# Loading of edge features and source indices split from the digit loads and run one group ahead, in the sync queue of a two-layer GNN kernel

A Trainium2 kernel in raw Bass, reviewed for correctness before it was run.

## The reference

~~~python
import numpy as np
import jax
import jax.numpy as jnp
def _softmax(x, axis=-1):
    return jax.nn.softmax(x, axis=axis)
def _gelu(x):
    return jax.nn.gelu(x, approximate=True)
def _silu(x):
    return jax.nn.silu(x)
def _sigmoid(x):
    return jax.nn.sigmoid(x)
def _layernorm(x, axis=-1, eps=1e-05):
    m = jnp.mean(x, axis=axis, keepdims=True)
    v = jnp.var(x, axis=axis, keepdims=True)
    return (x - m) / jnp.sqrt(v + eps)
def _scatter_add(tgt, idx, src, axis=0):
    return tgt.at[idx].add(src)
def _segment_sum(src, seg, n):
    return jax.ops.segment_sum(src, seg, n)
kernel_name = 'mk_gnn_resnorm_d2_gnn_r8_8b49ae'
def setup_inputs(seed: int=0):
    np.random.seed(seed)
    _w = jnp.asarray
    def _rec_inputs():
        import jax
        import jax.numpy as jnp
        _gk = jax.random.key(seed)
        x = -0.000202 + 1 * jax.random.normal(jax.random.fold_in(_gk, 1), (12500, 64), jnp.float32)
        src = jax.random.randint(jax.random.fold_in(_gk, 2), (400000,), 0, 12500, jnp.int32)
        dst = jnp.minimum((12500 * jax.random.uniform(jax.random.fold_in(_gk, 3), (400000,)) ** 2.0).astype(jnp.int32), 99999)
        _o = jnp.argsort(dst, stable=True)
        src = src[_o]
        dst = dst[_o]
        edge_attr_32 = -8.62073e-06 + 0.999901 * jax.random.normal(jax.random.fold_in(_gk, 11), (400000, 32), jnp.float32)
        return (x, src, dst, edge_attr_32)
    x, src, dst, edge_attr_32 = _rec_inputs()
    def _L0_gnn_setup():
        import jax, jax.numpy as jnp
        import numpy as np
        N_NODES = 12500
        N_EDGES = 125000
        NODE_DIM = 64
        EDGE_DIM = 32
        EPS = 1e-05
        SLOPE = 0.1
        def _mlp2(v, W1, b1, W2, b2):
            h = jax.nn.leaky_relu(v @ W1 + b1, negative_slope=SLOPE)
            return h @ W2 + b2
        key = jax.random.key(seed)
        ks = jax.random.split(key, 8)
        s = 0.05
        return {'x': jax.random.normal(ks[0], (N_NODES, NODE_DIM), dtype=jnp.float32), 'edge_attr': jax.random.normal(ks[1], (N_EDGES, EDGE_DIM), dtype=jnp.float32), 'W1n': jax.random.normal(ks[2], (NODE_DIM, 2 * NODE_DIM), dtype=jnp.float32) * s, 'b1n': jnp.zeros((2 * NODE_DIM,), dtype=jnp.float32), 'W2n': jax.random.normal(ks[3], (2 * NODE_DIM, NODE_DIM), dtype=jnp.float32) * s, 'b2n': jnp.zeros((NODE_DIM,), dtype=jnp.float32), 'W1e': jax.random.normal(ks[4], (EDGE_DIM, NODE_DIM), dtype=jnp.float32) * s, 'b1e': jnp.zeros((NODE_DIM,), dtype=jnp.float32), 'W2e': jax.random.normal(ks[5], (NODE_DIM, NODE_DIM), dtype=jnp.float32) * s, 'b2e': jnp.zeros((NODE_DIM,), dtype=jnp.float32), 'res_w': jnp.ones((1,), dtype=jnp.float32), 'dp_scale': jnp.ones((1,), dtype=jnp.float32), 'gamma': jnp.ones((NODE_DIM,), dtype=jnp.float32), 'beta': jnp.zeros((NODE_DIM,), dtype=jnp.float32), 'edge_index': jax.random.randint(ks[6], (2, N_EDGES), 0, N_NODES, dtype=jnp.int64) if jax.config.jax_enable_x64 else jax.random.randint(ks[6], (2, N_EDGES), 0, N_NODES, dtype=jnp.int32)}
    _L0_gnn_all = _L0_gnn_setup()
    _L0_gnn_in = {k: v for k, v in _L0_gnn_all.items() if k in ('W1n', 'b1n', 'W2n', 'b2n', 'W1e', 'b1e', 'W2e', 'b2e', 'res_w', 'dp_scale', 'gamma', 'beta')}
    del _L0_gnn_all
    def _L1_gnn_setup():
        import jax, jax.numpy as jnp
        import numpy as np
        N = 8192
        E = 131072
        K = 2
        key = jax.random.key(seed)
        k1, k2, k3, k4 = jax.random.split(key, 4)
        x = jax.random.normal(k1, (N, 64), dtype=jnp.float32)
        edge_index = jax.random.randint(k2, (2, E), 0, N, dtype=jnp.int64)
        W = jax.random.normal(k3, (64, 64), dtype=jnp.float32) * (1.0 / np.sqrt(64))
        b = jax.random.normal(k4, (64,), dtype=jnp.float32) * 0.01
        return {'x': x, 'edge_index': edge_index, 'W': W, 'b': b}
    _L1_gnn_all = _L1_gnn_setup()
    _L1_gnn_in = {k: v for k, v in _L1_gnn_all.items() if k in ('W', 'b')}
    del _L1_gnn_all
    return {'x': x, 'src': src, 'dst': dst, 'edge_attr_32': edge_attr_32, 'L0_gnn_W1n': _L0_gnn_in['W1n'], 'L0_gnn_b1n': _L0_gnn_in['b1n'], 'L0_gnn_W2n': _L0_gnn_in['W2n'], 'L0_gnn_b2n': _L0_gnn_in['b2n'], 'L0_gnn_W1e': _L0_gnn_in['W1e'], 'L0_gnn_b1e': _L0_gnn_in['b1e'], 'L0_gnn_W2e': _L0_gnn_in['W2e'], 'L0_gnn_b2e': _L0_gnn_in['b2e'], 'L0_gnn_res_w': _L0_gnn_in['res_w'], 'L0_gnn_dp_scale': _L0_gnn_in['dp_scale'], 'L0_gnn_gamma': _L0_gnn_in['gamma'], 'L0_gnn_beta': _L0_gnn_in['beta'], 'L1_gnn_W': _L1_gnn_in['W'], 'L1_gnn_b': _L1_gnn_in['b']}
def reference(x, src, dst, edge_attr_32, L0_gnn_W1n, L0_gnn_b1n, L0_gnn_W2n, L0_gnn_b2n, L0_gnn_W1e, L0_gnn_b1e, L0_gnn_W2e, L0_gnn_b2e, L0_gnn_res_w, L0_gnn_dp_scale, L0_gnn_gamma, L0_gnn_beta, L1_gnn_W, L1_gnn_b):
    import jax
    import jax.numpy as jnp
    def _L0_gnn_ref(x, edge_attr, W1n, b1n, W2n, b2n, W1e, b1e, W2e, b2e, res_w, dp_scale, gamma, beta, edge_index):
        import jax, jax.numpy as jnp
        import numpy as np
        N_NODES = 12500
        N_EDGES = 125000
        NODE_DIM = 64
        EDGE_DIM = 32
        EPS = 1e-05
        SLOPE = 0.1
        def _mlp2(v, W1, b1, W2, b2):
            h = jax.nn.leaky_relu(v @ W1 + b1, negative_slope=SLOPE)
            return h @ W2 + b2
        num_nodes = x.shape[0]
        x_t = _mlp2(x, W1n, b1n, W2n, b2n)
        e_t = _mlp2(edge_attr, W1e, b1e, W2e, b2e)
        src, dst = (edge_index[0], edge_index[1])
        msgs = x_t[src] * e_t * dp_scale
        aggregated = jax.ops.segment_sum(msgs, dst, num_segments=num_nodes)
        out = x + aggregated * res_w
        mu = jnp.mean(out, axis=-1, keepdims=True)
        var = jnp.mean(jnp.square(out - mu), axis=-1, keepdims=True)
        return (out - mu) * jax.lax.rsqrt(var + EPS) * gamma + beta
    def _L1_gnn_ref(x, edge_index, W, b):
        import jax, jax.numpy as jnp
        import numpy as np
        N = 8192
        E = 131072
        K = 2
        n = x.shape[0]
        loops = jnp.arange(n, dtype=edge_index.dtype)
        row = jnp.concatenate([edge_index[0], loops])
        col = jnp.concatenate([edge_index[1], loops])
        deg = jax.ops.segment_sum(jnp.ones_like(col, dtype=x.dtype), col, num_segments=n)
        deg_inv_sqrt = jnp.where(deg > 0, jax.lax.rsqrt(jnp.maximum(deg, 1e-12)), 0.0).astype(x.dtype)
        edge_weight = deg_inv_sqrt[row] * deg_inv_sqrt[col]
        h = x
        for _ in range(K):
            msgs = edge_weight[:, None] * h[col]
            h = jax.ops.segment_sum(msgs, row, num_segments=n)
        out = h @ W.T + b
        return out
    edge_index = jnp.stack([src, dst])
    x = _layernorm(x + _L0_gnn_ref(x, edge_attr_32, L0_gnn_W1n, L0_gnn_b1n, L0_gnn_W2n, L0_gnn_b2n, L0_gnn_W1e, L0_gnn_b1e, L0_gnn_W2e, L0_gnn_b2e, L0_gnn_res_w, L0_gnn_dp_scale, L0_gnn_gamma, L0_gnn_beta, edge_index), axis=-1)
    x = _layernorm(x + _L1_gnn_ref(x, edge_index, L1_gnn_W, L1_gnn_b), axis=-1)
    return x
_drawn_inputs = setup_inputs
def setup_inputs(seed=0):
    import zlib
    import numpy as np
    out = dict(_drawn_inputs(seed))
    spreads = {'L0_gnn_b1n': (0.0, 0.1),
     'L0_gnn_b2n': (0.0, 0.1),
     'L0_gnn_b1e': (0.0, 0.1),
     'L0_gnn_b2e': (0.0, 0.1),
     'L0_gnn_gamma': (1.0, 0.2),
     'L0_gnn_beta': (0.0, 0.1)}
    factors = {'L1_gnn_b': 4.86}
    for name, (base, spread) in spreads.items():
        noise = np.random.default_rng([zlib.crc32(name.encode()), seed]).standard_normal(out[name].shape)
        drawn = base * np.exp(spread * noise) if base else spread * noise
        out[name] = jnp.asarray(drawn.astype(out[name].dtype))
    for name, factor in factors.items():
        out[name] = (out[name] * factor).astype(out[name].dtype)
    return out
~~~

## The kernel before

This version passed the check below.

Parts that the change does not touch are left out, as marked.

~~~python
import concourse.bass as bass
from concourse import mybir
from contextlib import ExitStack
def gnn_two_layers(nc, x, src, dst, src_t, dst_t, edge_attr, W1n, b1n, W2n, b2n, W1e, b1e, W2e, b2e,
                   res_w, dp_scale, gamma, beta, W, b, out):
    f32, i32, bf16, u8 = mybir.dt.float32, mybir.dt.int32, mybir.dt.bfloat16, mybir.dt.uint8
    ALU, ACT, AX = mybir.AluOpType, mybir.ActivationFunctionType, mybir.AxisListType
    P = 128
    N, D = x.shape
    E, DE = src.shape[0], W1e.shape[0]
    HN = W1n.shape[1]
    EPS = 1e-5
    SLOPE = 0.1
    K = 25
    GE = K * P
    G = E // GE
    assert G * GE == E and HN == P and D == 64 and DE == 32
    B = -(-N // P)
    NL = N - (B - 1) * P
    IDS = 3 * D // 2
    R = IDS + 2
    PW = D + 2
    Q = 4
    S = -(-K // Q)
    W_OF = [min(Q, K - Q * s) for s in range(S)]
    BIAS = 2 * S
    BP = B
    NP = B // 2
    T = E // P
    assert B % 2 == 0 and NP % 2 == 1 and T == G * K and B * P <= 1 << 14
    assert S == 7 and G % 2 == 1 and B < 128
    RB = -(-(N + T) // (4 * P)) * 4
    PITCH = 1 << 14
    COLS = B * P
    IG = 7
    BG = B // IG
    RING = 4
    SEGS = [[(0, 48), (48, 80), (80, 100), (100, 112), (112, RB)], [(0, RB)]]
    NS = len(SEGS[0]) - 1
    HEAD = 35
    BETWEEN, FROM = 6, 28
    FILLS = 3
    assert (G - FROM) * BETWEEN <= HEAD * K and NP + FILLS * FROM >= RB + 2 * FILLS
    assert RB == G - 1 and BG * IG == B and BG % 2 == 0 and BG // 2 == 7
    assert all(r % RING == 0 for segs in SEGS for seg in segs for r in seg)
    ctx = ExitStack()
    with ctx:
        def sb(name, shape, dt=f32):
            return ctx.enter_context(nc.sbuf_tensor(name, shape, dt))
        def sem(name):
            return ctx.enter_context(nc.semaphore(name))
        node_rows = nc.dram_tensor("node_rows", [BP * P, D], f32).ap()
        counts = nc.dram_tensor("counts", [RB * P, PITCH], u8).ap()
        hop_parts = nc.dram_tensor("hop_parts", [BP * P, 3 * D], bf16).ap()
        digits = nc.dram_tensor("digits", [12, E], bf16).ap()
        row_ends = nc.dram_tensor("row_ends", [G * P, 1], f32).ap()
        range_dram = nc.dram_tensor("range_dram", [1, P], i32).ap()
        X = sb("X", [P, BP, D])
        PARTS_W = 2 * K * 3 * PW // 2
        TAB_W = (B + 1) * (D + 1)
        WORK_W = 2 * K * D + 2 * S * P
        ROWS_W = 2 * K * D
# ... lines 63 to 68 left out
        HP_W = RB * 3 * D // 2
        hop_in = arena[:, 0:HP_W].bitcast(bf16).rearrange("p (r f) -> p r f", f=3 * D)
        new_parts = arena[:, 0:B * 3 * D // 2].bitcast(bf16).rearrange("p (b t f) -> p b t f", t=3, f=D)
        RAW_W = RING * BG * P // 4
# ... lines 73 to 75 left out
        U = sb("U", [P, BP, D])
        H_all = sb("H", [P, B + 1, D])
        H = H_all[:, 0:B, :]
        cell = sb("cell", [P, T], i32)
        msg = work[:, 0:2 * K * D].rearrange("p (q k f) -> p q k f", q=2, k=K)
        ea = work[:, 2 * K * D:WORK_W].rearrange("p (q s e) -> p q s e", q=2, s=S)
        eaT = sb("eaT", [P, 4, P])
        hidden_v = sb("hidden_v", [P, 16 * P])
        hb = hidden_v[:, 0:8 * P].rearrange("p (a e) -> p a e", a=4)
        hl = hidden_v[:, 8 * P:16 * P].rearrange("p (a e) -> p a e", a=4)
        OH = sb("OH", [P, K, 2 * P], bf16)
        idx = sb("idx", [P, 2, K], i32)
        weight = sb("weight", [P, T], u8)
        X_flat = X[:, :, :].rearrange("p b f -> p (b f)")
        U_flat = U[:, :, :].rearrange("p b f -> p (b f)")
        left = X_flat[0:8, 0:GE // 2].bitcast(bf16)
        right = X_flat[0:8, GE // 2:GE].bitcast(bf16)
        same = [X_flat[:, GE:GE + K * P // 2].bitcast(bf16).rearrange("p (k e) -> p k e", k=K),
                U_flat[:, 4096:4096 + K * P // 2].bitcast(bf16).rearrange("p (k e) -> p k e", k=K)]
        ZW = COLS // 4
        zero_t = X_flat[:, GE + K * P // 2:GE + K * P // 2 + ZW // 4].bitcast(u8)
        assert GE + K * P // 2 + ZW // 4 <= (BP - 1) * D and 4096 + K * P // 2 <= BP * D
        iota_n = sb("iota_n", [P, P])
        iota_2 = sb("iota_2", [P, 2 * P], bf16)
# ... lines 100 to 148 left out
        parts_2 = H_all[:, :, :].rearrange("p b f -> p (b f)")[:, 0:PARTS_W].bitcast(bf16)\
            .rearrange("p (q k t f) -> p q k t f", q=2, k=K, t=3)
        src_g = arena[:, TAB_W + WORK_W:TAB_W + WORK_W + GE].bitcast(i32)
        row_t = tab[:, 0:T].bitcast(i32)
        tile_no = tab[:, GE:GE + T].bitcast(i32)
        whole = work[:, 0:GE].bitcast(i32)
        norms = X_flat[:, 0:GE]
        digit = [H_all[:, :, :].rearrange("p b f -> p (b f)")[:, a * GE // 2:(a + 1) * GE // 2].bitcast(bf16)
                 for a in range(3)]
        DIGIT_ROWS = [r for k in range(4) for r in ([6 + k], [2 + k])] + [[0, 10], [1, 11]]
        N_DIGITS = len(DIGIT_ROWS)
        rng_d = sb("rng_d", [1, 1, P], i32)
        bank = [ctx.enter_context(nc.psum_tensor(f"bank{i}", [P, 512], f32)) for i in range(6)]
        sums = ctx.enter_context(nc.psum_tensor("sums", [P, 2, 512], f32))
        s_turn = {k: sem(f"{k}_turns") for k in ("sync", "gpsimd", "vector", "scalar")}
        s_fill = sem("fills_landed")
        s_const = sem("constants_made")
# ... lines 166 to 182 left out
        s_nst = sem("node_rows_stored")
        s_ea = [sem(f"edge_features_in{q}") for q in range(2)]
        s_idx = [sem(f"src_indices_in{q}") for q in range(2)]
        s_ix6 = [sem(f"dst_indices_in{q}") for q in range(2)]
        s_l1 = sem("edge_layer1_done")
        s_eb = sem("edge_bias_done")
        s_lk = sem("edge_leaky_done")
# ... lines 190 to 206 left out
        s_segs = sem("waits_of_segments_made")
        s_f = sem("digits_of_group_in")
        s_zt = sem("zero_tile_made")
        s_fill0 = sem("counts_zeroed")
        s_gram = sem("edges_compared")
        s_same = sem("equal_edges_marked")
        s_eq = sem("counts_of_group_made")
# ... lines 214 to 224 left out
        s_added2 = sem("banks_added")
        s_rows = [[sem(f"rows_gathered{q}_{s}") for s in range(S)] for q in range(2)]
        s_var = sem("variance_made")
        s_dev = sem("deviation_made")
# ... lines 229 to 251 left out
        block = ctx.enter_context(nc.Block())
        def step(g, s):
            return g * S + s
        def through(n):
            return n + (1 + BIAS)
        def before(g, s):
            return step(g, s) - (1 if s == 0 else 2)
        def before4(g, s):
            return step(g, s) - (4 if s >= 4 else 7 if s == 3 else 3)
        def hidden(s):
            return bank[1 + s % 2]
        def edge_out(s):
            return bank[3 + s % 2]
        def ahead(g, q, s):
            if s < S:
                return g, q, s
            return None if isinstance(g, int) and g == G - 1 else (g + 1, 1 - q, s - S)
        def tiles(s):
            return slice(Q * s, Q * s + W_OF[s])
        def over(e, count, body, apart=0):
            for i in range(apart):
# ... lines 273 to 281 left out
        def group_before(i, g, q):
            return None if isinstance(g, int) and g == 0 else (g - 1, 1 - q)
        def pair_through(j):
            return j + 3
        def block_range(e, g, which):
            both = e.value_load(rng_d[0:1, which, bass.ds(g, 1)], min_val=0, max_val=257 * (B - 1))
            return (e.snap(both & 255, min_val=0, max_val=B - 1),
                    e.snap(both >> 8, min_val=0, max_val=B - 1))
        N_LOADS = 21
        dst_flat = dst_i.rearrange("p g k -> p (g k)")
# ... lines 292 to 313 left out
        def mark_and_add(e, regs, g, q, which, ids, table, width):
            seen, last_blk, last_row = regs
            lo, hi = block_range(e, g, which)
            with e.Fori(lo, hi + 1, 2) as blk:
                n = e.snap(seen)
                blk = a_block(blk)
                e.wait_ge(s_marks[S - 1], n + 1)
                nc.vector.tensor_scalar(local[:, q, :], ids[:, bass.ds(g * K, K)],
                                        block0[:, bass.ds(blk, 1)], None, ALU.subtract)\
                    .then_inc(s_local, 1)
                add_last(e, n, last_blk, last_row, table, width)
                e.wait_ge(s_local, n + 1)
                for s in range(S):
                    e.wait_ge(s_used[s], n + 1)
                    for k in range(Q * s, Q * s + W_OF[s]):
                        i = nc.vector.tensor_scalar(OH[:, k, :], iota_2[:, :], local[:, q, k:k + 1],
                                                    None, ALU.is_equal)
# ... lines 331 to 334 left out
        def add_last(e, n, last_blk, last_row, table, width):
            first = e.snap(last_blk, min_val=0, max_val=B - 1) * width
            row = sums[:, bass.ds(e.snap(last_row, min_val=0, max_val=1), 1), 0:2 * width]
            e.wait_ge(s_used[S - 1], n + 1)
            e.wait_ge(s_added, n + 1)
            part = table[:, bass.ds(first, 2 * width)]
            nc.vector.tensor_tensor(part, part, row.rearrange("p a f -> p (a f)"), ALU.add)\
                .then_inc(s_added, 1)
        def sum_by_node(e, v, regs, g, q, which, parts, width):
# ... lines 344 to 346 left out
            with e.Fori(lo, hi + 1, 2):
                n = e.snap(seen)
                e.wait_ge(s_added, e.snap(free))
                nc.tensor.matmul(sums[:, q, 0:2 * width], ones_b[0:1, :], zeros_b[:, 0:2 * width],
                                 start=True, stop=False)
                for s in range(S):
                    e.wait_ge(s_marks[s], n + 2)
                    for k in range(Q * s, Q * s + W_OF[s]):
                        for half in range(2):
                            for t in range(3):
# ... lines 357 to 366 left out
            nc.tensor.matmul(bank[0][0:1, 511:512], ones_b[0:1, 0:1],
                             zeros_b[:, 0:1], start=True, stop=True).then_inc(v.done, 1)
        def first_row(e, regs):
            e.reg_mov(regs[1], 0)
            e.reg_mov(regs[2], 1)
        def open_sums(e, regs, width):
            for s in range(S - 1):
                e.sem_inc(s_used[s], 1)
            nc.tensor.matmul(sums[:, 1, 0:2 * width], ones_b[0:1, :], zeros_b[:, 0:2 * width],
                             start=True, stop=True).then_inc(s_used[S - 1], 1)
            if regs is not None:
                e.reg_add(regs[0], regs[0], 1)
        def loads_before(h, seg, ig):
            lengths = [(r1 - r0) // RING for r0, r1 in SEGS[h]]
            return h * IG * RB // RING + IG * sum(lengths[:seg]) + ig * lengths[seg]
        def stores_to(a, n):
            return sum(len(DIGIT_ROWS[d]) for d in range(a, n, 3))
        def rounds_before(h, seg, ig):
            return sum(len(SEGS[n]) * IG for n in range(h)) + seg * IG + ig
        def row_of(v, n):
            return v.rearrange("(a n) -> a n", a=1) if n is None else \
                v.rearrange("(a n) -> a n", a=1).to_broadcast([n, v.shape[0]])
        @block.sync
        def _(e):
            e.dma_start(dst_g[0:G, :], dst.rearrange("(g e) -> g e", e=GE)).then_inc(s_dg, 16)
            e.dma_start(src_g[0:G, :], src.rearrange("(g e) -> g e", e=GE)).then_inc(s_gsrc, 16)
            e.dma_start(end_i[0:G, :], dst_t[P - 1:P, :].rearrange("a (g k) -> (a g) k", k=K)).then_inc(s_ends, 16)
            e.dma_start(cell[:, :], src_t).then_inc(s_turned, 16)
            e.dma_start(row_t, dst_t).then_inc(s_turned, 16)
            e.wait_ge(s_wzero, 1)
            e.dma_start(dst_i, dst.rearrange("(g p k) -> p g k", p=P, k=K)).then_inc(s_ids, 16)
            e.dma_start(row_ends.rearrange("(p n) a -> p (n a)", p=P), wT[:, :, :].rearrange("p a f -> p (a f)")
                        [:, 0:G]).then_inc(s_mark0, 16)
            e.wait_ge(s_rngd, 1)
            e.dma_start(range_dram[0:1, 0:G].rearrange("a g -> g a"), rng_i[0:G, 0:1])\
                .then_inc(s_rngst, 16)
            e.wait_ge(s_rngst, 16)
            e.dma_start(rng_d[0:1, 0, 0:G], range_dram[0:1, 0:G]).then_inc(s_rngld[0], 16)
            e.wait_ge(s_zt, 1)
            def zero_counts(n):
                e.dma_start(counts[bass.ds(n * P, P), 0:COLS].rearrange("p (n z) -> p n z", z=ZW),
                            zero_t.unsqueeze(1).to_broadcast([P, COLS // ZW, ZW])).then_inc(s_fill0, 16)
            def load_pair(i, j, q):
                e.wait_ge(s_xT, pair_through(j - 2))
                slot = ea[:, q, 0, :].rearrange("p (b f) -> p b f", b=2)
                if isinstance(j, int) and j == NP - 1:
                    e.dma_start(slot[:, 0, :], x[(B - 2) * P:(B - 1) * P, :]).then_inc(s_xr[q], 16)
                    e.dma_start(slot[0:NL, 1, :], x[(B - 1) * P:N, :]).then_inc(s_xr[q], 16)
                else:
                    e.dma_start(slot, x[bass.ds(j * (2 * P), 2 * P), :]
                                .rearrange("(b p) f -> p b f", p=P)).then_inc(s_xr[q], 16)
                zero_counts(j)
            over(e, NP, load_pair)
            e.wait_ge(s_nc, pair_through(NP - 1))
            e.dma_start(node_rows.rearrange("(b p) f -> p b f", p=P), U[:, :, :]).then_inc(s_nst, 16)
            e.wait_ge(s_endst, 16 * K)
            e.dma_start(ends, row_ends[0:RB * P, :].rearrange("(r p) a -> r (p a)", p=P)).then_inc(s_endld, 16)
            for n in range(N_DIGITS):
                e.wait_ge(s_digit, n + 1)
                for to in DIGIT_ROWS[n]:
                    e.dma_start(digits[to:to + 1, :].rearrange("a (g e) -> (a g) e", e=GE),
                                digit[n % 3][0:G, :]).then_inc(s_digst[n % 3], 16)
            for a in range(3):
                e.wait_ge(s_digst[a], 16 * stores_to(a, N_DIGITS))
            def load_features(i, g, q):
                first = e.snap(g * GE)
                e.wait_ge(s_l1, through(step(g - 2, S - 1)))
                e.dma_start(ea[:, q, :, :].rearrange("p s e -> p (s e)"), edge_attr[bass.ds(g * P, P), :])\
                    .then_inc(s_ea[q], 16)
                if not isinstance(i, int) or i > 0:
                    for s in range(S):
                        e.wait_ge(s_rows[q][s], i * (16 * W_OF[s]))
                        e.sem_inc(s_turn["sync"], 1)
                e.dma_start(idx[:, q, :], src[bass.ds(first, GE)].rearrange("(p k) -> p k", k=K))\
                    .then_inc(s_idx[q], 16)
                e.wait_ge(s_gram, through(step(g - 1, S - 1)))
                e.sem_inc(s_turn["sync"], 1)
                e.dma_start(left[2:8, :], digits[6:12, bass.ds(first, GE)]).then_inc(s_f, 16)
                e.dma_start(right[0:6, :], digits[0:6, bass.ds(first, GE)]).then_inc(s_f, 16)
            e.wait_ge(s_lr, 2)
            def load_and_fill(g):
                load_features(g // 2, g, g % 2)
                for n in range(NP + FILLS * g, min(NP + FILLS * (g + 1), RB)):
                    zero_counts(n)
            for g in range(FROM):
                load_and_fill(g)
            with e.Fori(FROM // 2, G // 2) as i:
                load_features(i, i * 2, 0)
                load_features(i, i * 2 + 1, 1)
            load_features(G // 2, G - 1, 0)
            e.wait_ge(s_fill0, 16 * RB)
            e.wait_ge(s_xz, 1)
            e.dma_start(X[:, 0:B - 1, :],
                        x[0:(B - 1) * P, :].rearrange("(b p) f -> p b f", p=P)).then_inc(s_xld, 16)
            e.dma_start(X[0:NL, B - 1, :], x[(B - 1) * P:N, :]).then_inc(s_xld, 16)
            def load_counts(h, seg, ig):
                r0, r1 = SEGS[h][seg]
                n0 = loads_before(h, seg, ig)
                with e.Fori(0, (r1 - r0) // RING) as n:
                    for a in range(RING):
                        e.wait_ge(s_conv[a], n + (n0 + 1))
                        e.dma_start(raw[:, a, :, :].rearrange("p b n -> p (b n)"),
                                    counts[bass.ds((n * RING + (r0 + a)) * P, P),
                                           ig * BG * P:(ig + 1) * BG * P]).then_inc(s_a[a], 16)
            e.wait_ge(s_segs, 1)
            for h in range(2):
                for seg in range(len(SEGS[h])):
                    if h == 0:
                        for q in range(2):
                            if seg < NS:
                                e.wait_ge(s_put[q], e.value_load(seg_i[0:1, q, seg:seg + 1], min_val=1,
                                                                 max_val=16 * K * ((G + 1) // 2)))
                                e.sem_inc(s_turn["sync"], 1)
                            else:
                                e.wait_ge(s_put[q], 16 * K * ((G + 1 - q) // 2))
                    for ig in range(IG):
                        load_counts(h, seg, ig)
            e.wait_ge(s_fin, 1)
            e.dma_start(out[0:(B - 1) * P, :].rearrange("(b p) f -> p b f", p=P), H[:, 0:B - 1, :])\
                .then_inc(s_out, 16)
            e.dma_start(out[(B - 1) * P:N, :], H[0:NL, B - 1, :]).then_inc(s_out, 16)
            e.wait_ge(s_out, 32)
        @block.gpsimd
        def _(e):
            e.memset(ident[:, :], 0.0).then_inc(s_fill, 1)
            e.memset(upper_f[:, :], 1.0).then_inc(s_fill, 1)
            e.memset(ones_b[:, :], 1.0).then_inc(s_fill, 1)
            e.memset(zeros_b[:, :], 0.0)
            e.memset(ones_ff[:, :], 1.0).then_inc(s_fill, 1)
            small = dict(channel_multiplier=0, allow_small_or_imprecise_dtypes=True)
            e.iota(iota_2[:, :], [[1, 2 * P]], base=0, **small)
            e.iota(block0[:, :], [[P, B + 1]], base=0, **small)
            lanes = dict(allow_small_or_imprecise_dtypes=True)
            e.iota(tile_of[:, :], [[1, K]], base=0, channel_multiplier=K, **lanes)
            e.iota(tile_first[:, :], [[0, 1]], base=0, channel_multiplier=K, **lanes)
            e.iota(row_no[:, :], [[1, P]], base=0, channel_multiplier=P, **lanes)
            e.iota(tile_no, [[1, T]], base=0, channel_multiplier=0)
            e.wait_ge(s_fill, 4)
            e.affine_select(out=ident[:, :], in_=ident[:, :], compare_op=ALU.not_equal, fill=1.0,
                            base=0, pattern=[[-1, P]], channel_multiplier=1)
            e.affine_select(out=upper_f[:, :], in_=upper_f[:, :], compare_op=ALU.is_gt, fill=0.0,
                            base=0, pattern=[[1, P]], channel_multiplier=-1).then_inc(s_const, 1)
            e.wait_ge(s_mark0, 16)
            e.wait_ge(s_endi, 1)
            for k in range(K):
                e.indirect_dma_start(
                    out=row_ends, out_offset=bass.IndirectOffsetOnAxis(ap=end_i[0:G, k:k + 1], axis=0),
                    in_=ones_ff[0:G, 0:1], in_offset=None).then_inc(s_endst, 16)
            def gather_nodes(g):
                q = g % 2
                if g >= 2:
                    e.wait_ge(s_msg, through(step(g - 2, S - 1)))
                e.wait_ge(s_idx[q], (g // 2 + 1) * 16)
                for k in range(K):
                    e.indirect_dma_start(
                        out=rows[:, q, k, :], out_offset=None, in_=node_rows,
                        in_offset=bass.IndirectOffsetOnAxis(ap=idx[:, q, k:k + 1], axis=0),
                    ).then_inc(s_rows[q][k // Q], 16)
            def put_cells(first, last):
                for t in range(first, last):
                    g = t // K
                    q = g % 2
# ... lines 529 to 532 left out
                    e.indirect_dma_start(
                        out=put_to,
                        out_offset=bass.IndirectOffsetOnAxis(ap=cell[:, t:t + 1], axis=0),
                        in_=weight[:, t:t + 1], in_offset=None).then_inc(s_put[q], 16)
            e.wait_ge(s_nst, 16)
            for g in range(G):
                gather_nodes(g)
                if g == FROM:
                    e.wait_ge(s_fill0, 16 * RB)
                if g >= FROM:
                    put_cells(BETWEEN * (g - FROM), BETWEEN * (g - FROM + 1))
            put = BETWEEN * (G - FROM)
            def gather_hop(h):
                e.wait_ge(s_pst, 16 * (h + 1))
                for r in range(RB):
                    e.indirect_dma_start(
                        out=hop_in[:, r, :], out_offset=None, in_=hop_parts,
                        in_offset=bass.IndirectOffsetOnAxis(ap=node_of_row[:, r:r + 1], axis=0),
                    ).then_inc(s_hin[h], 16)
            put_cells(put, HEAD * K)
# ... lines 553 to 556 left out
        def _(e):
# ... lines 558 to 569 left out
            for to, of in loads:
                e.dma_start(to, of).then_inc(s_load, 16)
            e.sem_inc(s_xTs, 2)
            e.sem_inc(s_nb, 2)
            e.wait_ge(s_load, 16 * N_LOADS)
            def node_copies(i, j, q):
# ... lines 576 to 583 left out
            over(e, NP, node_copies)
            e.sem_inc(s_eb, BIAS)
            e.sem_inc(s_same, BIAS)
            for a in (1, 3):
                e.sem_inc(s_conv[a], 1)
            def mark_same(g, q, s):
                w = W_OF[s]
                e.wait_ge(s_gram, through(step(g, s)))
                if s == 0:
                    e.wait_ge(s_eq, g + 1)
# ... lines 594 to 596 left out
            def add_bias(g, s):
                parts, cols = (P, 2 * P) if W_OF[s] == Q else (D, P)
                e.wait_ge(s_l1, through(step(g, s)))
                e.wait_ge(s_lk, through(before4(g, s)))
                nc.scalar.activation(hb[0:parts, s % 4, 0:cols], hidden(s)[0:parts, 0:cols],
                                     ACT.Identity, bias=b1e_c[0:parts, :]).then_inc(s_eb, 1)
            add_bias(0, 0)
            add_bias(0, 1)
            def high_of_step(g, q, s):
                e.wait_ge(s_msg, through(step(g, s)))
                make_high(e, v2, g, q, msg[:, q, tiles(s), 0:D], parts_2[:, q, tiles(s), 0, 0:D],
                          signal=(s == S - 1))
            e.sem_inc(v2.high, 2)
            e.sem_inc(v2.low, 2)
            def edge_copies(i, g, q):
                for s in range(S):
                    if (t := ahead(g, q, s + 2)) is not None:
                        add_bias(t[0], t[2])
                    if s == 1:
                        e.wait_ge(v2.done, g + 1)
                    if s > 0:
                        high_of_step(g, q, s - 1)
                    if s == 3 and (t := group_before(i, g, q)) is not None:
                        make_low(e, v2, t[0], msg[:, t[1], :, 0:D], parts_2[:, t[1]])
                    mark_same(g, q, s)
# ... lines 622 to 651 left out
            last.then_inc(s_wTs, 1)
            e.sem_inc(s_hTs, 2)
            def h2_copies(i, j, q):
                e.wait_ge(s_hT, pair_through(j))
# ... lines 656 to 661 left out
        def _(e):
            regs = [e.alloc_register(f"pe_{name}") for name in ("seen", "free")]
            e.reg_mov(regs[0], 0)
            for s_of, n in ((s_xT, 2), (s_n1, 2), (s_n2, 2), (s_l1, BIAS), (s_l2, BIAS),
                            (s_gram, BIAS), (v2.done, 2), (s_hT, 2), (s_lin, 2),
                            *((f, 1) for f in s_afree)):
                e.sem_inc(s_of, n)
            e.wait_ge(s_const, 1)
            e.wait_ge(s_load, 16 * N_LOADS)
            def node_network(i, j, q):
                e.wait_ge(s_xr[q], (i + 1) * 16 if not (isinstance(j, int) and j == NP - 1) else (i + 2) * 16)
                e.wait_ge(s_xTs, pair_through(j - 2))
                nc.tensor.transpose(bank[0][:, q * P:(q + 1) * P],
                                    ea[:, q, 0, :], ident[:, :]).then_inc(s_xT, 1)
                e.wait_ge(s_xTs, pair_through(j))
                e.wait_ge(s_nb, pair_through(j - 2))
# ... lines 678 to 699 left out
            def compare_edges(g, s):
                w = W_OF[s]
                if s == 0:
                    e.wait_ge(s_f, 32 * (g + 1))
                e.wait_ge(s_same, through(step(g, s) - 1))
                for k in range(w):
                    edges = slice((Q * s + k) * P, (Q * s + k + 1) * P)
                    mm = nc.tensor.matmul(bank[5][:, k * P:(k + 1) * P], left[:, edges], right[:, edges],
                                          start=True, stop=True)
                mm.then_inc(s_gram, 1)
            def layer1(g, q, s):
                e.wait_ge(s_eb, through(before(g, s)))
                o = hidden(s)
                if W_OF[s] == Q:
                    for h in range(2):
                        mm = nc.tensor.matmul(o[:, h * P:(h + 1) * P], w1e[:, h, :], ea[:, q, s, :],
                                              start=True, stop=True)
                else:
                    mm = nc.tensor.matmul(o[0:D, 0:P], w1e[0:DE, 0, 0:D], ea[0:DE, q, s, :],
                                          start=True, stop=True)
                mm.then_inc(s_l1, 1)
            def layer2(g, s):
                w = W_OF[s]
                e.wait_ge(s_lk, through(step(g, s)))
                e.wait_ge(s_msg, through(before(g, s)))
                o = edge_out(s)
                nc.tensor.matmul(o[:, 0:w * D], ones_b[0:3, :],
# ... lines 727 to 736 left out
            e.wait_ge(s_b3, 1)
            e.wait_ge(s_ea[0], 16)
            layer1(0, 0, 0)
            layer1(0, 0, 1)
            def edge_network(i, g, q):
                for s in range(S):
                    if (t := ahead(g, q, s + 2)) is not None:
                        if t[2] == 0:
                            e.wait_ge(s_ea[1 - q], (i + 1 + q) * 16)
                        layer1(*t)
                    layer2(g, s)
                    compare_edges(g, s)
                if (t := group_before(i, g, q)) is not None:
                    e.wait_ge(v2.low, t[0] + 3)
                    sum_by_node(e, v2, regs, *t, 0, parts_2[:, t[1]], D + 1)
# ... lines 752 to 754 left out
            def hop(h, seg, ig):
# ... lines 756 to 762 left out
                with e.Fori(0, (r1 - r0) // RING) as n:
                    for a in range(RING):
                        e.wait_ge(s_conv[a], n + (n0 + 2))
                        moving = hop_in[:, bass.ds(n * RING + (r0 + a), 1), :].rearrange("p a f -> p (a f)")
                        for b in range(BG):
                            o = hop_bank[b // 2][:, b % 2 * 3 * D:(b % 2 + 1) * 3 * D]
# ... lines 769 to 797 left out
        def _(e):
# ... lines 799 to 811 left out
            for s_of, n in ((s_nl, 2), (s_nc, 2), (s_lk, BIAS), (s_msg, BIAS), (s_eq, 2), *((s_conv[a], 1) for a in (0, 2)),
                            (s_h2, 2), (s_res, 2)):
                e.sem_inc(s_of, n)
            for counter in (s_added, *s_marks):
                e.sem_inc(counter, 1)
            nc.vector.memset(zero_t, 0.0).then_inc(s_zt, 1)
            nc.vector.memset(w1e[:, :, :], 0.0)
            nc.vector.memset(w2e[:, :, :], 0.0)
            nc.vector.memset(w1n[:, :, :], 0.0)
            nc.vector.memset(wT[:, :, :], 0.0)
            nc.vector.memset(ea[:, :, 0, :], 0.0).then_inc(s_wzero, 1)
            e.wait_ge(s_dg, 16)
            link(nc.vector.tensor_reduce(rng_f[0:G, 0:1], dst_g[0:G, :], AX.X, ALU.min))
# ... lines 825 to 841 left out
            def node_values(i, j, q):
# ... lines 843 to 846 left out
                e.wait_ge(s_n2, pair_through(j))
                nc.vector.tensor_copy(U[:, bass.ds(j * 2, 2), :],
                                      bank[3 + q][:, 0:2 * D].rearrange("p (b f) -> p b f", f=D))\
                    .then_inc(s_nc, 1)
# ... lines 851 to 861 left out
            for ids in (src_g, dst_g):
                for shift in (True, False):
# ... lines 864 to 870 left out
                    twice = digit[(made[0] - 1) % 3][0:G, :]
                    squares = tab[0:G, 0:GE]
                    link(nc.vector.tensor_tensor(squares, x_now, x_now, ALU.mult))
                    link(nc.vector.tensor_tensor(norms[0:G, :], norms[0:G, :], squares, ALU.add))
            link(nc.vector.tensor_copy(whole[0:G, :], norms[0:G, :]))
            high = tab[0:G, 0:GE].bitcast(i32)
            link(nc.vector.tensor_scalar(high, whole[0:G, :], 0xFF00, None, ALU.bitwise_and))
            keep_digit(lambda o: nc.vector.tensor_copy(o, high))
# ... lines 879 to 906 left out
            nc.vector.memset(parts_2[:, :, :, 0, D:PW], 1.0)
            nc.vector.memset(left, 1.0).then_inc(s_lr, 1)
            nc.vector.memset(right, 1.0).then_inc(s_lr, 1)
            e.wait_ge(s_load, 16 * N_LOADS)
            for part in range(3):
# ... lines 912 to 914 left out
            for part in range(1, 3):
                link(nc.vector.scalar_tensor_tensor(
                    out=b2e_3[:, :], in0=b2e_p[:, part, :], scalar=ident[0:3, part:part + 1],
                    in1=b2e_3[:, :], op0=ALU.mult, op1=ALU.add))
            e.sem_inc(s_b3, 1)
            e.wait_ge(s_ids, 16)
            e.wait_ge(s_rngld[0], 16)
            def leaky(g, s):
                parts, cols = (P, 2 * P) if W_OF[s] == Q else (D, P)
                e.wait_ge(s_eb, through(step(g, s)))
                e.wait_ge(s_l2, through(before4(g, s)))
                nc.vector.scalar_tensor_tensor(
                    out=hl[0:parts, s % 4, 0:cols], in0=hb[0:parts, s % 4, 0:cols], scalar=SLOPE,
                    in1=hb[0:parts, s % 4, 0:cols], op0=ALU.mult, op1=ALU.max).then_inc(s_lk, 1)
            leaky(0, 0)
            def messages(i, g, q):
                def message(s):
                    w = W_OF[s]
                    e.wait_ge(s_l2, through(step(g, s)))
                    e.wait_ge(s_rows[q][s], (i + 1) * (16 * w))
                    nc.vector.tensor_tensor(msg[:, q, tiles(s), 0:D],
                                            edge_out(s)[:, 0:w * D].rearrange("p (k f) -> p k f", f=D),
                                            rows[:, q, tiles(s), :], ALU.mult).then_inc(s_msg, 1)
                e.wait_ge(v2.low, g + 1)
                for s in range(S):
                    if (t := ahead(g, q, s + 1)) is not None:
                        leaky(t[0], t[2])
                    if s > 0:
                        message(s - 1)
                message(S - 1)
                make_rest1(e, v2, g, msg[:, q, :, 0:D], parts_2[:, q])
                if (t := group_before(i, g, q)) is not None:
                    mark_and_add(e, regs, *t, 0, dst_flat, tab, D + 1)
                make_rest2(e, v2, g, msg[:, q, :, 0:D], parts_2[:, q])
                e.wait_ge(s_same, through(step(g, S - 1)))
                with nc.allow_low_precision(reason="a count of at most 128 is exact in a byte"):
                    nc.vector.tensor_reduce(weight[:, bass.ds(g * K, K)], same[q], AX.X, ALU.add).then_inc(s_eq, 1)
            over_groups(e, messages, apart=1)
            mark_and_add(e, regs, G - 1, 0, 0, dst_flat, tab, D + 1)
            add_last(e, e.snap(regs[0]), regs[1], regs[2], tab, D + 1)
            e.wait_ge(s_added, e.snap(regs[0]) + 2)
            wide = [P, B, D]
            e.wait_ge(s_eq, G + 2)
# ... lines 958 to 986 left out
            def make_parts():
# ... lines 988 to 991 left out
                link(nc.vector.tensor_copy(new_parts[:, :, 2, :], H[:, :, :]))
                e.sem_inc(s_parts, 1)
                link(nc.vector.memset(H_all[:, :, :], 0.0))
            def convert_counts(h, seg, ig):
# ... lines 996 to 1026 left out
            add_sums(1)
            e.sem_inc(s_turn["vector"], 1)
            def h2_and_residual(i, j, q):
                pair = bass.ds(j * 2, 2)
                h2 = hb[:, q, 0:P].rearrange("p (b f) -> p b f", f=D)
                e.wait_ge(s_hT, pair_through(j - 2))
# ... lines 1033 to 1042 left out
            norm(H[:, :, :], H[:, :, :], U[:, :, :], 3)
            e.sem_inc(s_fin, 1)
_INS = ['x', 'src', 'dst', 'src_t', 'dst_t', 'edge_attr_32', 'L0_gnn_W1n', 'L0_gnn_b1n', 'L0_gnn_W2n', 'L0_gnn_b2n',
        'L0_gnn_W1e', 'L0_gnn_b1e', 'L0_gnn_W2e', 'L0_gnn_b2e', 'L0_gnn_res_w', 'L0_gnn_dp_scale',
        'L0_gnn_gamma', 'L0_gnn_beta', 'L1_gnn_W', 'L1_gnn_b']
def kernel(**inputs):
# ... lines 1049 to 1053 left out
    inputs = dict(inputs)
    for name in ("src", "dst"):
        inputs[name + "_t"] = inputs[name].reshape(-1, 128).T
    edge_attr = inputs["edge_attr_32"].reshape(-1, 128, 25, 32)
    steps = np.zeros((edge_attr.shape[0], 128, 28, 32), edge_attr.dtype)
    steps[:, :, :25] = edge_attr
    inputs["edge_attr_32"] = steps.reshape(-1, 128, 7, 4, 32).transpose(0, 3, 4, 2, 1).reshape(-1, 7 * 128)
    for name in _INS:
        a = np.ascontiguousarray(inputs[name])
        arrays[f"in_{name}"] = a
        args.append(nc.dram_tensor(f"in_{name}", a.shape, mybir.dt.from_np(a.dtype), kind="ExternalInput").ap())
    out = nc.dram_tensor("out", inputs["x"].shape, mybir.dt.float32, kind="ExternalOutput").ap()
# ... lines 1066 to 1069 left out
~~~

## The change

The old per-group load is split into `load_group`, which fetches edge features and source indices, and `load_digits`, which fetches the comparison operands `left` and `right`. Groups 0 and 1 are fetched as soon as the node rows have been sent to DRAM, so the row gathers need not wait for the id digits to be stored. In the steady loop the features and indices of group g+1 are requested before the digits of group g, which keeps the gathers one group ahead of the edge network.

~~~diff
--- before.py
+++ after.py
@@ -418,8 +418,26 @@
                 zero_counts(j)
             over(e, NP, load_pair)
             e.wait_ge(s_nc, pair_through(NP - 1))
             e.dma_start(node_rows.rearrange("(b p) f -> p b f", p=P), U[:, :, :]).then_inc(s_nst, 16)
+            def load_group(i, g, q):
+                e.wait_ge(s_l1, through(step(g - 2, S - 1)))
+                e.dma_start(ea[:, q, :, :].rearrange("p s e -> p (s e)"), edge_attr[bass.ds(g * P, P), :])\
+                    .then_inc(s_ea[q], 16)
+                if not isinstance(i, int) or i > 0:
+                    for s in range(S):
+                        e.wait_ge(s_rows[q][s], i * (16 * W_OF[s]))
+                        e.sem_inc(s_turn["sync"], 1)
+                e.dma_start(idx[:, q, :], src[bass.ds(g * GE, GE)].rearrange("(p k) -> p k", k=K))\
+                    .then_inc(s_idx[q], 16)
+            def load_digits(g):
+                first = e.snap(g * GE)
+                e.wait_ge(s_gram, through(step(g - 1, S - 1)))
+                e.sem_inc(s_turn["sync"], 1)
+                e.dma_start(left[2:8, :], digits[6:12, bass.ds(first, GE)]).then_inc(s_f, 16)
+                e.dma_start(right[0:6, :], digits[0:6, bass.ds(first, GE)]).then_inc(s_f, 16)
+            load_group(0, 0, 0)
+            load_group(0, 1, 1)
             e.wait_ge(s_endst, 16 * K)
             e.dma_start(ends, row_ends[0:RB * P, :].rearrange("(r p) a -> r (p a)", p=P)).then_inc(s_endld, 16)
             for n in range(N_DIGITS):
                 e.wait_ge(s_digit, n + 1)
@@ -427,34 +445,21 @@
                     e.dma_start(digits[to:to + 1, :].rearrange("a (g e) -> (a g) e", e=GE),
                                 digit[n % 3][0:G, :]).then_inc(s_digst[n % 3], 16)
             for a in range(3):
                 e.wait_ge(s_digst[a], 16 * stores_to(a, N_DIGITS))
-            def load_features(i, g, q):
-                first = e.snap(g * GE)
-                e.wait_ge(s_l1, through(step(g - 2, S - 1)))
-                e.dma_start(ea[:, q, :, :].rearrange("p s e -> p (s e)"), edge_attr[bass.ds(g * P, P), :])\
-                    .then_inc(s_ea[q], 16)
-                if not isinstance(i, int) or i > 0:
-                    for s in range(S):
-                        e.wait_ge(s_rows[q][s], i * (16 * W_OF[s]))
-                        e.sem_inc(s_turn["sync"], 1)
-                e.dma_start(idx[:, q, :], src[bass.ds(first, GE)].rearrange("(p k) -> p k", k=K))\
-                    .then_inc(s_idx[q], 16)
-                e.wait_ge(s_gram, through(step(g - 1, S - 1)))
-                e.sem_inc(s_turn["sync"], 1)
-                e.dma_start(left[2:8, :], digits[6:12, bass.ds(first, GE)]).then_inc(s_f, 16)
-                e.dma_start(right[0:6, :], digits[0:6, bass.ds(first, GE)]).then_inc(s_f, 16)
             e.wait_ge(s_lr, 2)
-            def load_and_fill(g):
-                load_features(g // 2, g, g % 2)
+            for g in range(FROM):
+                if g > 0:
+                    load_group((g + 1) // 2, g + 1, (g + 1) % 2)
+                load_digits(g)
                 for n in range(NP + FILLS * g, min(NP + FILLS * (g + 1), RB)):
                     zero_counts(n)
-            for g in range(FROM):
-                load_and_fill(g)
             with e.Fori(FROM // 2, G // 2) as i:
-                load_features(i, i * 2, 0)
-                load_features(i, i * 2 + 1, 1)
-            load_features(G // 2, G - 1, 0)
+                load_group(i, i * 2 + 1, 1)
+                load_digits(i * 2)
+                load_group(i + 1, i * 2 + 2, 0)
+                load_digits(i * 2 + 1)
+            load_digits(G - 1)
             e.wait_ge(s_fill0, 16 * RB)
             e.wait_ge(s_xz, 1)
             e.dma_start(X[:, 0:B - 1, :],
                         x[0:(B - 1) * P, :].rearrange("(b p) f -> p b f", p=P)).then_inc(s_xld, 16)
~~~

## The check

The check is the build for the chip, then a run in the instruction-level simulator with its race detector on. The run must end, and the outputs must be finite and agree with the reference within bounds. The ways it can end:

A. it passes
B. a data race: two accesses to the same memory (SBUF, PSUM or DRAM) that nothing orders, a PSUM bank conflict among them
C. a semaphore race: a wait that different increments can meet, or an increment or clear that is not ordered with a wait and can change what the wait sees
D. deadlock or hang: instructions wait on each other for ever, whether the build finds the cycle, the simulator stops, or the run times out
E. NaN or inf turns up in an output or on the way
F. wrong values: finite, but they differ from the reference by more than the check allows
G. a read of memory that was never written or still holds another tile's data, or an access out of bounds
H. the build refuses the kernel: no space, an operand or instruction that the hardware rules do not allow, or a check of the builder such as low-precision accumulation
I. the chip stops the program with an error

## The review, before the run

**Order of groups.** G = 400000 / 3200 = 125. `load_group(0, 0, 0)` and `load_group(0, 1, 1)` run early. The Python loop then issues groups 2 to 28 and digits 0 to 27. `Fori(14, 62)` issues groups 29 to 124 and digits 28 to 123, and `load_digits(G - 1)` ends it. Every group is loaded once, with the right parity and `i = g // 2`.

**Waits and deadlock.** For g = 0 and 1, `through(step(g - 2, S - 1))` is 7 and 14, and `s_l1` is seeded with 14, so both pass. `load_group(g+1)` waits for layer 1 and the gathers of group g-1. Those need only digits up to g-1, already queued. At s = 5, `edge_network` of g needs the features of g+1, which are queued before `load_digits(g)`. The fills still reach RB = 124, since 49 + 3·28 = 133. No cycle appears.

**`ea`.** Node pairs used `ea[:, q, 0, :]`. The early load follows `e.wait_ge(s_nc, pair_through(NP - 1))`, which lies behind the last transpose. `whole` covers `work[:, 0:3200]` and `ea` starts at 3200, so the norm scratch does not overlap it. Reuse is held by `s_l1`. Safe.

**`idx`.** Each slot is rewritten only after its former gathers landed, through `s_rows[q][s]` at `i * (16 * W_OF[s])`. In the loop, `i + 1` goes with group 2i+2. Safe.

**`left`/`right`.** These still sit behind the digit stores, `s_lr` and `s_gram`, and `s_f` still gains 32 per group. Safe.

**`rows`: the place that deserves the least trust.** The arena holds parts of widths TAB_W, WORK_W and ROWS_W. `src_g = arena[:, TAB_W + WORK_W:TAB_W + WORK_W + GE]` starts where the third part starts. Its width is GE = 3200, exactly `ROWS_W = 2 * K * D`. The definition of `rows` is not shown, but these widths place it on the same bytes. So `rows[:, 0]` covers columns 0 to 1599 of `src_g`, and `rows[:, 1]` covers columns 1600 to 3199.

VectorE reads `src_g` in `for ids in (src_g, dst_g):`, after the node loop whose last step raises `s_nc`. GpSimd writes `rows` in `gather_nodes`. For g < 2, after the Pool queue's start-up waits (`s_fill`, `s_mark0`, `s_endi`), its only gates are `e.wait_ge(s_nst, 16)` and `e.wait_ge(s_idx[q], (g // 2 + 1) * 16)`.

In the old code the index DMA was issued after `e.wait_ge(s_digst[a], ...)` for all ten digits. `s_idx` therefore also said, indirectly, that `src_g` had been consumed. The new code issues it just after the `node_rows` store and before the first `e.wait_ge(s_digit, n + 1)`. `s_nst` needs only the node values. Nothing now orders the gathers after the VectorE reads of `src_g`.

The overlap is real in time as well. The store moves 128·98·64·4 bytes, about 3.2 MB, or roughly 9 µs at the Trainium skill's HBM rate ("DMA: Bandwidth & Descriptors"). The source half of the digit loop makes several passes over [125, 3200] fp32. Each costs about 3.3 µs at one element per cycle or half that in the two-port mode, with waits on digit slots between them. Gathers of groups 0 and 1 can land while the second source pass still reads. Even with luckier timing no semaphore joins the two, and a race detector should report it before any output is compared. If it went unreported, node features would be read as ids and the duplicate-edge weights would be wrong.

**Other early starts.** PE's first `layer1` still waits for `s_b3`, which VectorE raises after the digits. `put_cells` and the fills keep their order. Shapes and dtypes of the DMAs are unchanged, and no arithmetic changes.

Chances: A 5%, B 85%, C 2%, D 2%, E 1%, F 3%, G 1%, H 1%, I 0%.

Forecast: B

## The result

The version failed with a data race.

~~~text
RaceCondition: Single-core race (core 0)
WRITE(arena) without proper synchronization with prior op READ(arena) which is DVE instruction #129, but this WRITE is only synchronized with DVE instructions through #122. The current op is SDMA packets on SWDGE queue 0 (qPoolDynamic) engines 0,1,2,3,4,5,6,7,8,9,10,11,12,13,14,15 (#25 on engine 0).
Prior Instruction I-31248 : DVE TensorScalarPtr wait:S[vector_op_done]>=20 out=[dt.int32@arena_set+6435:[[17752, 125], [1, 3200]]] in=[dt.int32@arena_set+11427:[[17752, 125], [1, 3200]], 127] op0=AluOpType.bitwise_and reverse0=False op1=AluOpType.bypass reverse1=False apply_transpose=False is_tensor_scalar_addr=False is_scalar_tensor_tensor=False is_tensor_tensor_scan=False negate_second_output=False  update:S[vector_op_done]++1
Current Instruction I-3167 :  PL DMACopy out=[dt.float32@arena_set+11427:[[17752, 128], [1, 64]]] in=[dt.float32@node_rows_set:[[64, 12544], [1, 64]], dt.int32@idx_set:[[50, 128], [1, 1]], R[Pool_last_index_3165]] queue=qPoolDynamic mode=Copy oob_is_err=True cce_op=AluOpType.bypass single_packet=False ant_dge_precooked=False  update:S[rows_gathered0_0]+=16
~~~

## The repair

A later version passed the same check. Against the failing version:

~~~diff
--- before.py
+++ after.py
@@ -142,21 +142,21 @@
         seg_i = sb("seg_i", [1, 2, NS], i32)
         seg_w = sb("seg_w", [1, 2, NS])
         end_i = sb("end_i", [P, K], i32)
         end_f = sb("end_f", [P, K])
         node_of_row = sb("node_of_row", [P, RB], i32)
         added = sb("added", [P, 2, 2, D])
         dst_g = OH[:, :, :].rearrange("p k e -> p (k e)").bitcast(i32)
         parts_2 = H_all[:, :, :].rearrange("p b f -> p (b f)")[:, 0:PARTS_W].bitcast(bf16)\
             .rearrange("p (q k t f) -> p q k t f", q=2, k=K, t=3)
-        src_g = arena[:, TAB_W + WORK_W:TAB_W + WORK_W + GE].bitcast(i32)
+        src_g = tab[:, GE:2 * GE].bitcast(i32)
         row_t = tab[:, 0:T].bitcast(i32)
-        tile_no = tab[:, GE:GE + T].bitcast(i32)
+        tile_no = arena[:, TAB_W + WORK_W:TAB_W + WORK_W + T].bitcast(i32)
         whole = work[:, 0:GE].bitcast(i32)
         norms = X_flat[:, 0:GE]
         digit = [H_all[:, :, :].rearrange("p b f -> p (b f)")[:, a * GE // 2:(a + 1) * GE // 2].bitcast(bf16)
                  for a in range(3)]
         DIGIT_ROWS = [r for k in range(4) for r in ([6 + k], [2 + k])] + [[0, 10], [1, 11]]
         N_DIGITS = len(DIGIT_ROWS)
         rng_d = sb("rng_d", [1, 1, P], i32)
         bank = [ctx.enter_context(nc.psum_tensor(f"bank{i}", [P, 512], f32)) for i in range(6)]
         sums = ctx.enter_context(nc.psum_tensor("sums", [P, 2, 512], f32))
~~~

## Why

**Cause.** `src_g` and `rows` share bytes in `arena`. TAB_W = 99 · 65 = 6435 and WORK_W = 3200 + 1792 = 4992, so `src_g = arena[:, TAB_W + WORK_W:TAB_W + WORK_W + GE].bitcast(i32)` starts at column 11427. The tool gives the same start for both sides of the conflict. The read is `arena_set+11427:[[17752, 125], [1, 3200]]`, which is `src_g[0:G, :]`. The write is `arena_set+11427:[[17752, 128], [1, 64]]` with `update:S[rows_gathered0_0]+=16`, which is `rows[:, 0, 0, :]`.

**The two accesses.** The prior operation is a VectorE `bitwise_and` of `src_g` with 127. Its output at `arena_set+6435` is the start of `work`, where `whole` lies. It therefore belongs to the digit passes under `for ids in (src_g, dst_g):`. The current operation is the first gather. The Pool queue first issues 25 scatters into `row_ends`, which take numbers 0 to 24. Number 25 is then `gather_nodes(0)` with k = 0, which agrees with `#25 on engine 0`.

**The lost order.** After the Pool queue's start-up waits (`s_fill`, `s_mark0`, `s_endi`), the gathers for g < 2 wait only for `e.wait_ge(s_nst, 16)` and `e.wait_ge(s_idx[q], (g // 2 + 1) * 16)`. Before the change, sync issued the first index load after `e.wait_ge(s_digst[a], 16 * stores_to(a, N_DIGITS))`. Each of those stores had waited for `e.wait_ge(s_digit, n + 1)`, which VectorE raises as it makes the digits. `s_idx` therefore also carried the fact that VectorE had finished with `src_g`.

The change put `load_group(0, 0, 0)` and `load_group(0, 1, 1)` right after the `node_rows` store. That store waits for `s_nc`, so both of the gather's waits now reach back only to the node values. The tool sees VectorE ordered through #122, while the read is #129. That fits a chain that ends at the last node copy, but the printed code does not let the numbers be counted out, nor does it show where `s_endi` is raised.

**The repair.** `src_g = tab[:, GE:2 * GE].bitcast(i32)` moves the ids to columns 3200 to 6399 of `tab`, which is 6435 wide. The gathers into `rows` do not write there, and `squares` and `high` use only `tab[0:G, 0:GE]`. `row_t` ends at column 3124. This removes the overlap itself, so it is a cure and the early loads stay.

The second line is needed for the first. `tile_no` held columns 3200 to 6324 of `tab`, and now takes the first 3125 columns of the `rows` region instead. GpSimd writes it at the start. Its readers are in lines left out, and the passing run indicates that they are ordered before the gathers. Both changed lines belong to the cure.

**Not settled.** The run stopped at the first conflict. The other gathers of groups 0 and 1 fall on the same 3200 columns under the same gates, but no report shows them. Whether values would have come out wrong in that run is not shown either. Moving the early loads back behind the digit stores would restore the old order (not run), at the price of the overlap the change set out to gain.

## On a chip

Yes, if the timing falls that way: the gather would write float node features over source ids that VectorE has still to read, giving wrong digits and then possibly wrong edge counts. This rests on the code and on the Trainium skill's architecture overview ("Trainium Architecture — The Big Picture"), by which engines run in parallel and are ordered only through semaphores. No chip run is shown.

## The review in hindsight

The review was right in letter, buffer and both sides of the conflict. What decided it was asking what else the old wait had guaranteed: "`s_idx` therefore also said, indirectly, that `src_g` had been consumed." It then named two gates for g < 2, `s_nst` and `s_idx`, and found that neither reaches past the node values.

The definition of `rows` was not printed. The review inferred its place from matching widths, `ROWS_W = 2 * K * D` against GE = 3200, and said so. The tool's offset 11427 confirms it.

One small looseness: it called `whole` only "the norm scratch", while the report shows the source-digit `bitwise_and` writing at that address too. Nothing in its conclusion depends on that.

## What to carry to other kernels

When a load is issued earlier, list every fact its completion semaphore used to imply, not only that its own data has landed. Here an index load came after the digit stores, so its semaphore also protected scratch lying under the gather's destination. For each consumer released by the moved load, work out the byte ranges it writes and look for aliased views whose last reader or writer is now unordered. If an overlap is found, moving the scratch off the early destination can keep the gain. Then check each view that moved, the scratch and whatever it displaced, against every other user of its new bytes.
